# A change to a kernel

A Trainium2 kernel in raw Bass. Each change is traced through the code before it is run; then its result is given, and at the end why.

## The kernel

This version passes the check below. Parts that the changes do not touch are left out, as marked.

~~~python
from contextlib import ExitStack
import numpy as np
import concourse.bass as bass
from concourse import mybir
from concourse.bass import ds
ALU = mybir.AluOpType
ACT = mybir.ActivationFunctionType
F32 = mybir.dt.float32
BF16 = mybir.dt.bfloat16
I32 = mybir.dt.int32
AX = mybir.AxisListType
P = 128
EPS = 1e-5
def wait(eng, sem, value):
    if not (isinstance(value, int) and value <= 0):
        eng.wait_ge(sem, value)
class Steps:
    def __init__(self, eng, sem, unit, per_unit):
        self.eng, self.sem, self.base, self.per_unit, self.n = eng, sem, unit * per_unit, per_unit, 0
# ... lines 20 to 28 left out
        last = dve.bn_stats(stats[:, t, :], X[:, t, :])
# ... lines 30 to 32 left out
        last = dve.bn_aggr(mv[:, t, :], stats[:, t, :])
# ... lines 34 to 43 left out
        last = dve.tensor_scalar(HS[:, t, :], X[:, t, :], mv[:, t, 0:1], rs[:, t:t + 1],
                                 ALU.subtract, ALU.mult)
    last.then_inc(hs_ready, 1)
# ... lines 47 to 55 stand in the diff
    TERMS = [(0, 0), (1, 0), (2, 0), (0, 1), (1, 1), (0, 2)]
# ... lines 57 to 65 left out
    A_FRONT, A_SCM, A_POST = LN_STEPS + 3, 3 * QUARTERS, T + 22
# ... lines 67 to 75 left out
    with ExitStack() as ctx:
        def sb(name, shape, dt=F32):
            return ctx.enter_context(nc.sbuf_tensor(f"{tag}_{name}", shape, dt))
        def sem(name):
            return new_sem(f"ffn_{name}")
# ... lines 81 to 95 left out
        mT = sb("mT", [PARTS * HQ, S], BF16)
# ... lines 97 to 106 stand in the diff
        gt, eq = (qres[:, i * T * E * E:(i + 1) * T * E * E].rearrange("p (t e j) -> p t e j", t=T, e=E) for i in range(2))
# ... lines 108 to 110 left out
        hot, picked = sb("hot", [P, T, 2, E]), sb("picked", [P, T, 2, E])
# ... lines 112 to 118 stand in the diff
        var_ready, sd_ready, hs_ready = sem("var_ready"), sem("sd_ready"), sem("hs_ready")
# ... lines 120 to 127 left out
        sce_filled, probs_ready = sem("sce_filled"), sem("probs_ready")
# ... lines 129 to 136 stand in the diff
        pads_ready, pads_stored = sem("pads_ready"), sem("pads_stored")
# ... lines 138 to 151 stand in the diff
                    b = k * 2 + (START + 1 + odd)
                    turn(b, b + 1, b + 2, b - 1, (START + 1 + odd) % 2)
            for b in range(START + 1 + full // 2 * 2, END + 1):
                turn(b if b < END else None, b + 1 if b + 1 < END else None,
                     b + 2 if b + 2 < END else None, b - 1)
        def parity(unit, offset, par):
            if par is not None:
                return (par + offset) % 2
            return unit % 2 if unit is not None else None
        block = ctx.enter_context(nc.Block())
        @block.sync
        def _(sp):
            def load(a):
                sp.dma_start(X[:, :, :], x_in[a - START].rearrange("(t p) d -> p t d", p=P)).then_inc(x_loaded, 16)
            def stack_half(a, half, par, free):
# ... lines 167 to 171 left out
                for n, (i, j) in enumerate(TERMS):
                    at = slice(n * KPH, (n + 1) * KPH)
                    for to, source in ((QS[par], q_scr[i]), (KS[par], k_scr[j])):
                        sp.dma_start(to[at, heads, :], source.rearrange("(h k) t -> k h t", k=KPH)[:, heads, :]) \
                          .then_inc(half_loaded[half], 16)
            def maxima(a, q, par):
# ... lines 178 to 180 left out
                sp.dma_start(QS[par][K_MAX:K_EXP, q * HQ:(q + 1) * HQ, :],
# ... lines 182 to 189 stand in the diff
                    wait(sp, half_loaded[1], f * HALF)
# ... lines 191 to 204 left out
                        maxima(s, q, par_s)
# ... lines 206 to 211 stand in the diff
            sp.wait_ge(split_stored, 32 * END)
            sp.wait_ge(rows_stored, ROWS * END)
            sp.wait_ge(pads_stored, 16 * E * (nth + 1))
        @block.gpsimd
        def _(pool):
            pool.memset(half[:, :], 0.5).then_inc(init, 1)
            pool.memset(zero[:, :], 0.0).then_inc(init, 1)
            pool.memset(zero_rows[:, :], 0.0).then_inc(init, 1)
            def prepare_stacks(i, done):
                pool.memset(QS[i][0:K_MAX, :, :], 0.0).then_inc(init, 1)
                pool.memset(KS[i][0:K_MAX, :, :], 0.0).then_inc(init, 1)
# ... lines 223 to 232 stand in the diff
# ... lines 233 to 237 left out
            def split_k(a):
# ... lines 239 to 243 left out
# ... lines 244 to 251 stand in the diff
                for t in range(T):
# ... lines 253 to 259 stand in the diff
            def turn(e, s, f, p, par=None):
                if f is not None:
# ... lines 262 to 271 stand in the diff
                    out=xs, out_offset=bass.IndirectOffsetOnAxis(ap=pad_i[:, e:e + 1], axis=0),
                    in_=zero_rows[:, :], in_offset=None).then_inc(pads_stored, 16)
        @block.scalar
        def _(act):
# ... lines 276 to 282 left out
            def evacuate_qk(a):
# ... lines 284 to 289 left out
                act.activation(kf[:, :], SIDE[1][:, :], ACT.Identity, bias=w["k_b"][:, 0:1]).then_inc(k_ready, 1)
# ... lines 291 to 301 stand in the diff
            def pv_out(a, q):
                if q == 0:
                    wait(act, pvT_filled, a * T)
# ... lines 305 to 311 stand in the diff
                        for i in range(g * HQ, (g + 1) * HQ):
                            act.wait_ge(sce_filled, e * SC + i + 1)
                            wait(act, pv_used, e * SC + i - 7)
                            act.activation(PT[:, i % 8, :], SCE[i % 2][:, :], ACT.Exp).then_inc(probs_ready, 1)
# ... lines 316 to 319 left out
                    if e is not None and g % HQ == 0 and g >= HQ:
# ... lines 321 to 327 stand in the diff
# ... lines 328 to 367 left out
            def evacuate_mT(a, q):
                dve.wait_ge(mT_filled, a * QUARTERS + q + 1)
# ... lines 370 to 402 stand in the diff
                    dve.wait_ge(ex_ready, a + 1)
# ... lines 404 to 417 left out
# ... lines 418 to 424 stand in the diff
                if n == 1:
                    s.own(dve.tensor_scalar(small[:, :], small[:, :], 1e-8, None, ALU.add))
                    s.own(dve.reciprocal(small[:, :], small[:, :]))
                if n == 2:
                    s.own(dve.tensor_tensor(comb[:, :, :], comb[:, :, :], per_token, ALU.mult))
                if n < HQ - 1:
                    return
                s.own(dve.tensor_tensor(picked[:, :, :, :], hot[:, :, :, :],
# ... lines 433 to 439 stand in the diff
                    s.own(dve.tensor_tensor(row[:, :, :], prefix,
                                            start_row[:, :].unsqueeze(1).to_broadcast([P, T, E]), ALU.add))
# ... lines 442 to 455 stand in the diff
                s_post = Steps(dve, dve_post, p, A_POST) if p is not None else None
                for g in range(GROUPS):
                    for i in range(g * HQ, (g + 1) * HQ):
                        if s is not None:
                            maximum(s, i)
                        if s is not None and i < 2:
                            evacuate_v(s, parity(s, 1, par), i)
# ... lines 463 to 469 stand in the diff
                        if g % HQ == HQ - 1:
# ... lines 471 to 480 left out
            for i in range(2):
# ... lines 482 to 488 stand in the diff
        @block.tensor
        def _(pe):
# ... lines 491 to 511 left out
            def project_v(a, t):
# ... lines 513 to 515 left out
# ... lines 516 to 522 stand in the diff
                    if t == 1 and first == 0:
                        pe.wait_ge(v_ready, min(a + 3, END) if isinstance(a, int) else a + 3)
                    if t >= 2 and first == 0:
                        pe.wait_ge(ao_ready, a * T + t - 1)
                    for q in (first, first + 1):
                        last = pe.transpose(SIDE[t % 2][:, q * P:(q + 1) * P], PVS[:, q, t * P:(t + 1) * P],
                                            ident[:, :])
# ... lines 530 to 568 stand in the diff
                    for earlier in range(t):
                        last = pe.matmul(to, w["ones_b"][:, :], chosen[:, earlier, :], start=(earlier == 0),
                                         stop=(t == T and earlier == T - 1))
                    if t < T:
# ... lines 573 to 585 stand in the diff
# ... lines 586 to 615 left out
            def turn(e, s, f, p, par=None):
# ... lines 617 to 619 left out
                for g in range(GROUPS):
                    for i in range(g * HQ, (g + 1) * HQ):
                        if e is not None:
                            score(e, i, par_e)
# ... lines 624 to 630 stand in the diff
                        turn_maxima(s, g // HQ - 1)
# ... lines 632 to 634 left out
                if e is not None:
                    for i in range((GROUPS - 1) * HQ, GROUPS * HQ):
# ... lines 637 to 643 stand in the diff
    RUNGS = tokens // P + 1
    PAIRS = 2 * tokens // P
    with ExitStack() as ctx:
        def sb(name, shape, dt=F32):
            return ctx.enter_context(nc.sbuf_tensor(f"{tag}_{name}", shape, dt))
        count, tiles, ends = sb("count", [P, E]), sb("tiles", [P, E]), sb("ends", [P, E])
        above = sb("above", [P, E, RUNGS])
        low, lower = sb("low", [P, E, E]), sb("total", [P, 1])
# ... lines 652 to 654 left out
        expert, first, at = sb("expert", [P, NT]), sb("first", [P, NT]), sb("at", [P, NT])
        step = new_sem("tables_step")
# ... lines 657 to 661 left out
        def _(dve):
# ... lines 663 to 693 left out
# ... lines 694 to 702 stand in the diff
        def sb(name, shape, dt=F32):
# ... lines 704 to 711 stand in the diff
        w1_ready = sem("w1_ready")
# ... lines 713 to 716 left out
        XB, HB, OB = bank[0:2], bank[2:4], bank[6:8]
# ... lines 718 to 731 left out
        def _(sp):
            def load(s, k):
                buf, j = s % 2, k * 2 + s
                at = sp.value_load(tables[0:1, 1, ds(j, 1)], min_val=0, max_val=xs.shape[0] - P)
                wait(sp, xT_filled, j + (BASE - 1))
                sp.dma_start(XN[:, buf, :], xs[ds(at, P), :]).then_inc(x_loaded[buf], 16)
# ... lines 738 to 743 left out
            for buf in range(2):
                sp.wait_ge(y_stored[buf], 16 * (BEFORE[buf] + (NT + 1 - buf) // 2))
        @block.gpsimd
        def _(pool):
            def slot(s, k):
# ... lines 749 to 758 stand in the diff
            def slot(s, k):
                if live(s, k, 1):
                    buf, j = (s - 1) % 2, k * 2 + (s - 1)
# ... lines 762 to 770 left out
        def _(dve):
            def slot(s, k):
                if live(s, k, 0):
# ... lines 774 to 786 stand in the diff
                                      w["b1"][:, ds(e * FC, FC)].unsqueeze(2).to_broadcast([P, FC, P]),
                                      ALU.add).then_inc(h_ready, 1)
                if live(s, k, 2):
                    buf, j = (s - 2) % 2, k * 2 + (s - 2)
# ... lines 791 to 800 left out
        def _(pe):
            def slot(s, k):
                if live(s, k, 0):
# ... lines 804 to 821 stand in the diff
                    e = pe.value_load(tables[0:1, 0, ds(j, 1)], min_val=0, max_val=E - 1)
                    if s == 2:
                        pe.wait_ge(w2_loaded, 48 * (nth + 1))
# ... lines 825 to 831 left out
def combine(nc, new_sem, tag, nth, xr, ys, x_out, routing, dims):
    B, S, D = dims[0:3]
    T = S // P
# ... lines 835 to 837 left out
    with ExitStack() as ctx:
        def sb(name, shape, dt=F32):
            return ctx.enter_context(nc.sbuf_tensor(f"{tag}_{name}", shape, dt))
        def sem(name):
            return new_sem(f"combine_{name}")
# ... lines 843 to 923 left out
def attention_pass(nc, new_sem, tag, xr, ys, x_mid, x_out, bank, ident, ident_b, w, load, routing,
                   B, S, D, H, DK, LSEG):
    T, DC, NSEG, PAIRS = S // P, D // P, S // LSEG, H // 2
# ... lines 927 to 930 left out
    QK = 2 * PAIRS
# ... lines 932 to 940 left out
    ORDER = [item for place in PLACES for item in place]
    COUNT = {"hsT": DC, "qk": QK, "v": T, "sk": T, "mem": U}
    assert len(PLACES) == 2 * SLOTS and len(ORDER) == sum(COUNT.values())
    with ExitStack() as ctx:
        def sb(name, shape, dt=F32):
            return ctx.enter_context(nc.sbuf_tensor(f"{tag}_{name}", shape, dt))
        def sem(name):
            return new_sem(f"{tag}_{name}")
# ... lines 949 to 955 left out
        hsT = sb("hsT", [P, DC, S])
# ... lines 957 to 963 stand in the diff
        SS = sb("SS", [P, 2, H, LSEG])
# ... lines 965 to 976 left out
        la_loaded, gate_exp, gate_step = sem("loaded"), sem("gate_exp"), sem("gate_step")
        low_ready, ex_ready, sqk_ready = sem("low_ready"), sem("ex_ready"), sem("sqk_ready")
# ... lines 979 to 990 left out
        def run_turns(eng, turn):
            turn(None, 0, 1)
            turn(0, 1, 0)
            with eng.Fori(0, (B - 4) // 2) as k:
                for odd in range(2):
                    b = k * 2 + (1 + odd)
                    turn(b, b + 1, (1 + odd) % 2)
            for b in range(1 + (B - 4) // 2 * 2, B):
                turn(b, b + 1 if b + 1 < B else None, b % 2)
# ... lines 1000 to 1051 left out
        def _(act):
# ... lines 1053 to 1055 left out
            def evacuate(kind, i, n, par):
# ... lines 1057 to 1064 left out
                if kind == "v":
                    act.activation(V[par][:, i, :, 0:DK], source.rearrange("p (h v) -> p h v", v=DK),
                                   ACT.Copy).then_inc(drained[kind], 1)
                if kind == "sk":
                    if i == 0:
                        wait(act, filled["mem"], n * U)
# ... lines 1071 to 1078 stand in the diff
                for kind, i in PLACES[place - 1] if place else []:
                    if kind == "qk":
                        exponential(i, n)
            def turn(b, n, par):
# ... lines 1083 to 1114 left out
        def _(dve):
# ... lines 1116 to 1186 left out
            def prepare(place, n, par):
# ... lines 1188 to 1199 stand in the diff
                        if i >= 1:
# ... lines 1201 to 1249 left out
            def project_out(g):
                pe.wait_ge(attT_ready, g + 1)
                for c in range(KC):
                    last = pe.matmul(OB[:, 0:D], attT[:, c, :], w["la_o"][:, c, :],
                                     start=(c == 0), stop=(c == KC - 1))
                last.then_inc(o_filled, 1)
# ... lines 1256 to 1360 left out
def macaron(nc, x, Wq, Wk, Wv, betas, Wo, q_w, q_b, k_w, k_b, v_w, v_b, o_w, o_b,
            router_w, router_b, w1, b1, w2, b2, out):
    B, S, D = x.shape
    E, _, F = w1.shape
    H = 16
    LAT = k_w.shape[1]
    KPH, HD = LAT // H, D // H
    AH, ADK = betas.shape[1], betas.shape[3]
    LSEG = 64
    DC, FC = D // P, F // P
    TOKENS = B * S
    REG = region_rows(TOKENS)
    NT = 2 * TOKENS // P + E - 1
    assert LAT == P and AH * ADK == Wq.shape[1]
    with ExitStack() as ctx:
        def sb(name, shape, dt=F32):
            return ctx.enter_context(nc.sbuf_tensor(name, shape, dt))
        semaphores = {}
        def sem(name):
            if name not in semaphores:
                semaphores[name] = ctx.enter_context(nc.semaphore(name))
            return semaphores[name]
        bank = [ctx.enter_context(nc.psum_tensor(f"bank{i}", [P, 512], F32))[:, :] for i in range(8)]
        ident = sb("ident", [P, P])
        tri = sb("tri", [P, E, E])
        w = {
            "q_w": sb("q_w", [P, DC, LAT]), "k_w": sb("k_w", [P, DC, LAT]), "v_w": sb("v_w", [P, DC, LAT]),
# ... lines 1388 to 1394 stand in the diff
            "rung": sb("rung", [P, B * S // P + 1]), "tile": sb("tile", [P, NT]),
        }
# ... lines 1397 to 1403 stand in the diff
        scratch = [nc.dram_tensor(n, s, BF16, kind="Internal").ap() for n, s in
# ... lines 1405 to 1411 stand in the diff
# ... lines 1412 to 1415 left out
                plain = [
# ... lines 1417 to 1422 left out
# ... lines 1423 to 1429 stand in the diff
                def _(sp):
                    sp.dma_start(q_full[:, :, :], q_w.rearrange("(c p) n -> p c n", p=P)).then_inc(q_full_loaded, 16)
                    for h in range(H):
                        sp.dma_start(w["q_bs"][h * KPH:(h + 1) * KPH, :],
                                     q_b[h * HD:h * HD + KPH].rearrange("(p one) -> p one", one=1)).then_inc(loaded, 16)
# ... lines 1435 to 1454 left out
                def _(dve):
# ... lines 1456 to 1462 left out
                    for c in range(DC):
                        dve.tensor_copy(w["q_w"][:, c, :].rearrange("p (h k) -> p h k", k=KPH),
                                        q_full[:, c, :].rearrange("p (h x) -> p h x", x=HD)[:, :, 0:KPH]).then_inc(made, 1)
                    dve.wait_ge(loaded, QB)
                    dve.tensor_scalar(w["q_bs"][:, :], w["q_bs"][:, :], 1.0 / float(np.sqrt(KPH)), None,
# ... lines 1468 to 1484 stand in the diff
                w["b2"] = inner.enter_context(nc.sbuf_tensor(f"{tag}_b2", [P, E * D], F32))
                def load_w2(sp, part):
                    es = slice(part * E // 2, (part + 1) * E // 2)
                    sp.dma_start(w["w2"][:, :].rearrange("p (e c d) -> p e c d", e=E, c=FC)[:, es, :, :],
                                 w2.rearrange("e (c p) d -> p e c d", p=P)[:, es, :, :]).then_inc(w2_loaded, 16)
                def load(sp):
# ... lines 1491 to 1497 stand in the diff
# ... lines 1498 to 1530 left out
~~~

## The check

Each version is built for the chip and then run in the instruction-level simulator with its race detector on. The run must end, and the outputs must be finite and agree with the reference within bounds. A version can fail by a data race, a semaphore race, a deadlock, NaN or inf, wrong values, a read of memory that it has not written, or a refusal by the build. The simulator fills memory that was never written with NaN and refuses most reads of bytes that still belong to an earlier tile.

## Change 1, to the kernel above

~~~diff
--- before.py
+++ after.py
@@ -47,9 +47,9 @@
 def region_rows(tokens):
     return tokens + P
 def attend_and_route(nc, new_sem, tag, nth, x_in, xr_out, xs, bank, ident, tri, w, scratch, routing, dims,
-                     load_w1):
+                     fold):
     B, S, D, H, HD, KPH, E, F = dims
-    T, DC = S // P, D // P
+    T, DC, FC = S // P, D // P, F // P
     QUARTERS = 4
     HQ = H // QUARTERS
     PARTS = 3
@@ -97,10 +97,8 @@
         PT = sb("PT", [P, 8, S])
         PVS = sb("PVS", [P, QUARTERS, S])
         rec = sb("rec", [P, T, H])
-        AO = sb("AO", [P, T, H * KPH])
+        AO = [sb(f"AO{i}", [P, T, H * KPH]) for i in range(2)]
         aoT = sb("aoT", [P, S])
-        mlaT = sb("mlaT", [P, DC, S])
-        NAT = sb("nat", [P, T, D])
         L = sb("L", [P, T, E])
         pr = sb("pr", [P, T, E])
         small = sb("small", [P, T])
@@ -112,7 +110,7 @@
         row, rows_f, weights = sb("row", [P, T, E]), sb("rows_f", [P, T, 2]), sb("weights", [P, T, 2])
         rows_i = sb("rows_i", [P, T, 2], I32)
         pad_f, pad_i = sb("pad_f", [P, E]), sb("pad_i", [P, E], I32)
-        zero_rows = sb("zero_rows", [P, D])
+        zero_rows = sb("zero_rows", [P, H * KPH])
         zero, half = sb("zero", [P, 1]), sb("half", [P, T])
         pool_carrier = sb("pool_carrier", [P, 1])
         x_loaded, xr_ready, xr_stored = sem("x_loaded"), sem("xr_ready"), sem("xr_stored")
@@ -129,8 +127,6 @@
         pv_used, pvs_ready = sem("pv_used"), sem("pvs_ready")
         pvT_filled, ao_ready = sem("pvT_filled"), sem("ao_ready")
         aoT_filled, aoT_ready = sem("aoT_filled"), sem("aoT_ready")
-        mla_filled, mlaT_ready = sem("mla_filled"), sem("mlaT_ready")
-        nat_filled, nat_ready = sem("nat_filled"), sem("nat_ready")
         router_filled, logits_ready, ex_ready = sem("router_filled"), sem("logits_ready"), sem("ex_ready")
         chosen_ready, prefix_filled, rows_ready, rows_stored = (
             sem("chosen_ready"), sem("prefix_filled"), sem("rows_ready"), sem("rows_stored"))
@@ -138,14 +134,24 @@
         dve_front, dve_scm, dve_post, pool_front = sem("dve_front"), sem("dve_scm"), sem("dve_post"), sem("pool_front")
         xr_half = sem("xr_half")
         dve_pads, carried, rows_out = sem("dve_pads"), sem("carried"), sem("rows_out")
+        owT_filled, owT_ready = sem("owT_filled"), sem("owT_ready")
+        fold_filled, fold_ready = sem("fold_filled"), sem("fold_ready")
+        wide_ready = sem("wide_ready")
+        small_filled, small_ready, folded = sem("small_filled"), sem("small_ready"), sem("folded")
         init = sem("init")
         N_INIT = 9
         INIT = N_INIT * (nth + 1)
         SCE, SIDE, PVB, SCM = bank[0:2], bank[2:4], bank[4], bank[5:8]
-        def run_turns(eng, turn):
+        def run_turns(eng, turn, after_first=None, after_second=None, after_third=None):
             turn(None, None, START, None)
+            if after_first is not None and fold is not None:
+                after_first()
             turn(None, START, START + 1, None)
+            if after_second is not None and fold is not None:
+                after_second()
             turn(START, START + 1, START + 2, None)
+            if after_third is not None and fold is not None:
+                after_third()
             full = B - 3
             with eng.Fori(0, full // 2) as k:
                 for odd in range(2):
@@ -182,8 +188,6 @@
                              m_scr[q].rearrange("(c h) t -> c h t", h=HQ)).then_inc(m_loaded[q], 16)
             def turn(e, s, f, p, par=None):
                 par_s, par_f = parity(s, 1, par), parity(f, 0, par)
-                if e is None and s is not None:
-                    load_w1(sp)
                 if f is not None:
                     sp.wait_ge(xr_ready, f + 1)
                     sp.dma_start(xr_out[f - START].rearrange("(t p) d -> p t d", p=P), XR[:, :, :]).then_inc(xr_stored, 16)
@@ -206,6 +210,8 @@
                 if f is not None:
                     stack_half(f, 1, par_f, (e + 1) * SC if e is not None else None)
             load(START)
+            if fold is not None:
+                fold["load"](sp)
             run_turns(sp, turn)
             sp.wait_ge(xr_stored, 16 * END)
             sp.wait_ge(m_stored, 16 * QUARTERS * END)
@@ -223,10 +229,13 @@
                 pool.wait_ge(init, INIT - N_INIT + done + 2)
                 pool.memset(KS[i][K_MAX:K_EXP, :, :], 1.0).then_inc(init, 1)
                 pool.wait_ge(init, INIT - N_INIT + done + 3)
+            if fold is not None:
+                pool.tensor_copy(fold["o_b_wide"][:, :, :], w["o_b"][:, :].unsqueeze(2).to_broadcast([P, DC, P])) \
+                    .then_inc(wide_ready, 1)
             prepare_stacks(0, 3)
             if nth == 0:
                 pool.memset(pool_carrier[:, :], 0.0).then_inc(carried, 1)
-                pool.memset(NAT[:, 0, 0:1], 0.0).then_inc(rows_out, 1)
+                pool.memset(AO[0][:, 0, 0:1], 0.0).then_inc(rows_out, 1)
             nothing = zero[:, :].to_broadcast([P, S])
             def residual(a):
                 pool.wait_ge(hs_ready, a + 1)
@@ -244,8 +253,8 @@
                 s.own(pool.tensor_tensor(k3[:, 1, :], kres[:, :], nothing, ALU.add))
                 pool.tensor_tensor(k3[:, 2, :], kres[:, :], k3[:, 1, :], ALU.subtract).then_inc(k3_ready, 1)
                 s.end()
-            def send_rows(a):
-                pool.wait_ge(nat_ready, (a + 1) * 2)
+            def send_rows(a, par):
+                pool.wait_ge(ao_ready, (a + 1) * T)
                 pool.wait_ge(rows_ready, a + 1)
                 pool.wait_ge(rows_out, a + 1)
                 pool.tensor_tensor(pool_carrier[:, :], zero[:, :], zero[:, :], ALU.add).then_inc(carried, 1)
@@ -253,7 +262,7 @@
                     for n in range(2):
                         pool.indirect_dma_start(
                             out=xs, out_offset=bass.IndirectOffsetOnAxis(ap=rows_i[:, t, n:n + 1], axis=0),
-                            in_=NAT[:, t, :], in_offset=None).then_inc(rows_stored, 16)
+                            in_=AO[par][:, t, :], in_offset=None).then_inc(rows_stored, 16)
                 pool.wait_ge(carried, a + 2)
                 pool.wait_ge(rows_stored, (a + 1) * ROWS)
                 pool.tensor_tensor(pool_carrier[:, :], zero[:, :], zero[:, :], ALU.add).then_inc(rows_out, 1)
@@ -262,10 +271,16 @@
                     residual(f)
                     split_k(f)
                 if p is not None:
-                    send_rows(p)
+                    send_rows(p, parity(p, 1, par))
                 if s is None and p is None:
                     prepare_stacks(1, 6)
-            run_turns(pool, turn)
+            def complete_biases():
+                pool.wait_ge(small_ready, 1)
+                pool.wait_ge(fold["b_loaded"], 16)
+                pool.tensor_tensor(w["logit_b"][:, :], fold["small"][:, E:2 * E], w["router_b"][:, :],
+                                   ALU.add).then_inc(folded, 1)
+                pool.tensor_tensor(w["b1"][:, :], w["b1"][:, :], fold["small"][:, 2 * E:], ALU.add).then_inc(folded, 1)
+            run_turns(pool, turn, after_second=complete_biases)
             pool.wait_ge(pads_ready, nth + 1)
             for e in range(E):
                 pool.indirect_dma_start(
@@ -291,11 +306,6 @@
             def evacuate_aoT(a):
                 act.wait_ge(aoT_filled, a + 1)
                 act.activation(aoT[:, :], SIDE[0][:, :], ACT.Copy).then_inc(aoT_ready, 1)
-            def evacuate_mla(a):
-                for c in range(DC):
-                    act.wait_ge(mla_filled, a * DC + c + 1)
-                    act.activation(mlaT[:, c, :], SIDE[1 - c][:, :], ACT.Identity,
-                                   bias=w["o_b"][:, c:c + 1]).then_inc(mlaT_ready, 1)
             def router_exp(a):
                 act.wait_ge(logits_ready, a + 1)
                 act.activation(L[:, :, :], L[:, :, :], ACT.Exp).then_inc(ex_ready, 1)
@@ -305,7 +315,7 @@
                 act.wait_ge(pv_used, a * SC + (q + 1) * PER_Q)
                 act.activation(PVS[:, q, :], PVB[:, :], ACT.Copy).then_inc(pvs_ready, 1)
             FRONT = {0: root, 4: evacuate_hsT, 5: evacuate_qk}
-            POST = {3: evacuate_aoT, 7: evacuate_mla, 9: router_exp}
+            POST = {3: evacuate_aoT, 7: router_exp}
             def turn(e, s, f, p, par=None):
                 for g in range(GROUPS):
                     if e is not None:
@@ -321,7 +331,15 @@
                         pv_out(e, g // HQ - 1)
                 if e is not None:
                     pv_out(e, QUARTERS - 1)
-            run_turns(act, turn)
+            def evacuate_folds():
+                act.wait_ge(owT_filled, 1)
+                act.activation(fold["owT"][:, :, :].rearrange("p c k -> p (c k)"), SCE[0][:, 0:D], ACT.Copy).then_inc(owT_ready, 1)
+                for e in range(E):
+                    act.wait_ge(fold_filled, e + 1)
+                    act.activation(w["w1"][:, e * F:(e + 1) * F], SCE[(e + 1) % 2][:, 0:F], ACT.Copy).then_inc(fold_ready, 1)
+                act.wait_ge(small_filled, 1)
+                act.activation(fold["small"][:, :], PVB[:, 0:E * (2 + FC)], ACT.Copy).then_inc(small_ready, 1)
+            run_turns(act, turn, after_first=evacuate_folds)
         @block.vector
         def _(dve):
             def evacuate_v(a, par, n):
@@ -370,33 +388,25 @@
                 wait(dve, m_stored, (a * QUARTERS + q) * 16)
                 dve.tensor_copy(mT[:, :], SCM[max_slot(q) % 3].bitcast(BF16)[0:PARTS * HQ, 0:S]).then_inc(scm_drained, 1)
             def divide(ts):
-                def piece(a, s, n):
+                def piece(a, s, n, par):
                     for t in ts[n - 2:n - 1] if n >= 2 else ():
                         dve.wait_ge(pvT_filled, a * T + t + 1)
                         out = SIDE[t % 2][:, :].rearrange("p (h c) -> p h c", c=PV_W)
                         s.own(dve.reciprocal(rec[:, t, :], out[:, :, KPH]))
-                        dve.tensor_tensor(AO[:, t, :].rearrange("p (h k) -> p h k", k=KPH), out[:, :, 0:KPH],
+                        dve.tensor_tensor(AO[par][:, t, :].rearrange("p (h k) -> p h k", k=KPH), out[:, :, 0:KPH],
                                           rec[:, t, :].unsqueeze(2).to_broadcast([P, H, KPH]),
                                           ALU.mult).then_inc(ao_ready, 1)
                 return piece
-            def natural(a, s, step):
-                if step == 2:
-                    dve.wait_ge(rows_out, a + 1)
-                for n in (step - 2,) if step >= 2 else ():
-                    dve.wait_ge(nat_filled, a * 2 + n + 1)
-                    dve.tensor_tensor(NAT[:, 2 * n:2 * n + 2, :], SIDE[1 - n][:, :].rearrange("p (t d) -> p t d", d=D),
-                                      w["o_b_row"][:, :].unsqueeze(1).to_broadcast([P, 2, D]),
-                                      ALU.add).then_inc(nat_ready, 1)
             per_token = small[:, :].unsqueeze(2).to_broadcast([P, T, E])
-            def logits(a, s, n):
+            def logits(a, s, n, par):
                 if n < HQ - 1:
                     return
                 dve.wait_ge(router_filled, a + 1)
                 s.own(dve.tensor_tensor(L[:, :, :], SIDE[1][:, 0:T * E].rearrange("p (t e) -> p t e", e=E),
-                                        w["router_b"][:, :].unsqueeze(1).to_broadcast([P, T, E]), ALU.add))
+                                        w["logit_b"][:, :].unsqueeze(1).to_broadcast([P, T, E]), ALU.add))
                 s.own(dve.tensor_reduce(small[:, :], L[:, :, :], AX.X, ALU.max))
                 dve.tensor_tensor(L[:, :, :], L[:, :, :], per_token, ALU.subtract).then_inc(logits_ready, 1)
-            def rank_experts(a, s, n):
+            def rank_experts(a, s, n, par):
                 if n == 0:
                     return
                 if n == 1:
@@ -418,7 +428,7 @@
                 dve.tensor_scalar(chosen[:, :, :], rank[:, :, :], 1.5, None, ALU.is_lt).then_inc(chosen_ready, 1)
                 for n in range(2):
                     dve.tensor_scalar(hot[:, :, n, :], rank[:, :, :], float(n), None, ALU.is_equal)
-            def weigh_experts(a, s, n):
+            def weigh_experts(a, s, n, par):
                 if n == 0:
                     s.own(dve.scalar_tensor_tensor(comb[:, :, :], rank[:, :, :], 1.5, pr[:, :, :], ALU.is_lt, ALU.mult))
                     s.own(dve.tensor_reduce(small[:, :], comb[:, :, :], AX.X, ALU.add))
@@ -433,7 +443,7 @@
                                         comb[:, :, :].unsqueeze(2).to_broadcast([P, T, 2, E]), ALU.mult))
                 s.own(dve.tensor_reduce(weights[:, :, :], picked[:, :, :, :], AX.X, ALU.add))
                 s.own(dve.tensor_scalar(CW[:, ds((a - START) * T, T), :], weights[:, :, :], OUT_SCALE, None, ALU.mult))
-            def place(a, s, n):
+            def place(a, s, n, par):
                 if n == 0:
                     dve.wait_ge(prefix_filled, a + 1)
                     prefix = SIDE[0][:, 0:T * E].rearrange("p (t e) -> p t e", e=E)
@@ -442,14 +452,15 @@
                     s.own(dve.tensor_tensor(start_row[:, :], start_row[:, :], SIDE[0][:, T * E:(T + 1) * E], ALU.add))
                 if n != 2:
                     return
+                dve.wait_ge(rows_out, a + 1)
                 s.own(dve.tensor_tensor(picked[:, :, :, :], hot[:, :, :, :],
                                         row[:, :, :].unsqueeze(2).to_broadcast([P, T, 2, E]), ALU.mult))
                 s.own(dve.tensor_reduce(rows_f[:, :, :], picked[:, :, :, :], AX.X, ALU.add))
                 s.own(dve.tensor_scalar(ROW[:, ds((a - START) * T, T), :], rows_f[:, :, :], 0.0, None, ALU.add))
                 dve.tensor_copy(rows_i[:, :, :], rows_f[:, :, :]).then_inc(rows_ready, 1)
             FRONT = {0: variance, 1: normalise, 6: split_q}
-            POST = {1: divide((0, 1)), 2: divide((2, 3)), 8: natural, 9: logits, 10: rank_experts,
-                    11: weigh_experts, 13: place}
+            POST = {1: divide((0, 1)), 2: divide((2, 3)), 7: logits, 8: rank_experts,
+                    9: weigh_experts, 12: place}
             def turn(e, s, f, p, par=None):
                 s_scm = Steps(dve, dve_scm, s, A_SCM) if s is not None else None
                 s_front = Steps(dve, dve_front, f, A_FRONT) if f is not None else None
@@ -463,7 +474,7 @@
                         if f is not None and g in FRONT:
                             FRONT[g](f, s_front, i % HQ)
                         if p is not None and g in POST:
-                            POST[g](p, s_post, i % HQ)
+                            POST[g](p, s_post, i % HQ, parity(p, 1, par))
                     if s is not None:
                         if g % HQ == 0 and g >= 1:
                             evacuate_mT(s, g // HQ - 1)
@@ -482,7 +493,9 @@
                 last = dve.memset(V[i][:, :, :, KPH:KPH + 1], 1.0)
             s.own(last)
             s.own(dve.tensor_copy(start_row[:, :], w["region"][:, :]))
-            run_turns(dve, turn)
+            def await_biases():
+                dve.wait_ge(folded, 2)
+            run_turns(dve, turn, after_third=await_biases)
             s.own(dve.tensor_tensor(pad_f[:, :], start_row[:, :], w["partition"][:, 0:1].to_broadcast([P, E]), ALU.add))
             dve.tensor_copy(pad_i[:, :], pad_f[:, :]).then_inc(pads_ready, 1)
             s.end()
@@ -516,7 +529,7 @@
                 if t == T - 1:
                     last.then_inc(v_filled, 1)
             def turn_pv(ts):
-                def piece(a, n):
+                def piece(a, n, par):
                     t, first = ts[n // 2], n % 2 * 2
                     if n == 0:
                         pe.wait_ge(pvs_ready, (a + 1) * QUARTERS)
@@ -530,39 +543,22 @@
                     if first:
                         last.then_inc(pvT_filled, 1)
                 return piece
-            def turn_ao(a, t):
+            def turn_ao(a, t, par):
                 if t == 0:
                     pe.wait_ge(ao_ready, (a + 1) * T)
-                last = pe.transpose(SIDE[0][:, t * P:(t + 1) * P], AO[:, t, :], ident[:, :])
+                last = pe.transpose(SIDE[0][:, t * P:(t + 1) * P], AO[par][:, t, :], ident[:, :])
                 if t == T - 1:
                     last.then_inc(aoT_filled, 1)
-            def release_ao(a, n):
+            def release_ao(a, n, par):
                 if n == 0:
                     pe.wait_ge(aoT_ready, a + 1)
-            def project_out(a, c):
-                if c == 0:
-                    pe.wait_ge(aoT_ready, a + 1)
-                if c < DC:
-                    pe.matmul(SIDE[1 - c][:, :], w["o_w"][:, c * P:(c + 1) * P], aoT[:, :],
-                              start=True, stop=True).then_inc(mla_filled, 1)
-            def natural(a, t):
-                if t % 2 == 0:
-                    pe.wait_ge(mlaT_ready, a * DC + t // 2 + 1)
-                last = pe.matmul(SIDE[1 - t // 2][:, (t % 2) * D:(t % 2 + 1) * D], aoT[:, t * P:(t + 1) * P],
-                                 w["o_w"][:, :], start=True, stop=True)
-                if t % 2:
-                    last.then_inc(nat_filled, 1)
-            def router(a, t):
-                if t == 0:
-                    pe.wait_ge(nat_ready, a * 2 + 1)
-                for c in range(DC):
-                    last = pe.matmul(SIDE[1][:, t * E:(t + 1) * E], mlaT[:, c, t * P:(t + 1) * P],
-                                     w["router_w"][:, c, :], start=(c == 0), stop=(c == DC - 1))
+            def router(a, t, par):
+                last = pe.matmul(SIDE[1][:, t * E:(t + 1) * E], aoT[:, t * P:(t + 1) * P], w["logit_w"][:, :],
+                                 start=True, stop=True)
                 if t == T - 1:
                     last.then_inc(router_filled, 1)
-            def prefix(a, n):
+            def prefix(a, n, par):
                 if n == 0:
-                    pe.wait_ge(nat_ready, a * 2 + 2)
                     pe.wait_ge(chosen_ready, a + 1)
                 for t in (0, 1) if n == 0 else (n + 1,):
                     to = SIDE[0][:, t * E:(t + 1) * E]
@@ -573,13 +569,13 @@
                         last = pe.matmul(to, w["before_b"][:, :], chosen[:, t, :], start=(t == 0), stop=True)
                 if n == HQ - 1:
                     last.then_inc(prefix_filled, 1)
-            def release_post(a, n):
+            def release_post(a, n, par):
                 if n == 0:
                     pe.wait_ge(logits_ready, a + 1)
                     pe.wait_ge(rows_ready, a + 1)
             FRONT = {4: turn_hs, 5: project_qk, 6: release_front, 15: project_v}
-            POST = {1: turn_pv((0, 1)), 2: turn_pv((2, 3)), 3: turn_ao, 4: release_ao, 7: project_out,
-                    8: natural, 9: router, 12: prefix, 14: release_post}
+            POST = {1: turn_pv((0, 1)), 2: turn_pv((2, 3)), 3: turn_ao, 4: release_ao, 7: router,
+                    11: prefix, 14: release_post}
             def score_for_max(a, i, par):
                 n = score_slot(i)
                 if i % (SC // 2) == 0:
@@ -624,7 +620,7 @@
                         if s is not None:
                             score_for_max(s, i, par_s)
                         if p is not None and g in POST:
-                            POST[g](p, i % HQ)
+                            POST[g](p, i % HQ, parity(p, 1, par))
                         if f is not None and g in FRONT:
                             FRONT[g](f, i % HQ)
                     if s is not None and g % HQ == 0 and g >= 1:
@@ -637,7 +633,33 @@
                         weigh(e, i, par_e)
                 if s is not None:
                     turn_maxima(s, QUARTERS - 1)
-            run_turns(pe, turn)
+            def fold_weights():
+                for c in range(DC):
+                    last = pe.transpose(SCE[0][:, c * P:(c + 1) * P], w["o_w"][:, c * P:(c + 1) * P], ident[:, :])
+                last.then_inc(owT_filled, 1)
+                pe.wait_ge(owT_ready, 1)
+                pe.wait_ge(wide_ready, 1)
+                for at, left in ((0, fold["owT"]), (E, fold["o_b_wide"])):
+                    for c in range(DC):
+                        pe.matmul(PVB[:, at:at + E], left[:, c, :], w["router_w"][:, c, :], start=(c == 0), stop=(c == DC - 1))
+                for e in range(E):
+                    if e % (E // 2) == 0:
+                        pe.wait_ge(fold["w1_loaded"][e // (E // 2)], 16)
+                    wait(pe, fold_ready, e - 1)
+                    for c in range(DC):
+                        last = pe.matmul(SCE[(e + 1) % 2][:, 0:F], fold["owT"][:, c, :], fold["w1"][:, e, c, :],
+                                         start=(c == 0), stop=(c == DC - 1))
+                    last.then_inc(fold_filled, 1)
+                    for f in range(FC):
+                        at = 2 * E + e * FC + f
+                        for c in range(DC):
+                            last = pe.matmul(PVB[:, at:at + 1], fold["w1"][:, e, c, f * P:(f + 1) * P],
+                                             w["o_b"][:, c:c + 1], start=(c == 0), stop=(c == DC - 1))
+                last.then_inc(small_filled, 1)
+            def release_folds():
+                pe.wait_ge(fold_ready, E)
+                pe.wait_ge(small_ready, 1)
+            run_turns(pe, turn, after_first=fold_weights, after_second=release_folds)
 def tile_tables(nc, new_sem, tag, nth, w, tri, routing, tokens, E, NT, load):
     REG = region_rows(tokens)
     start_row, tables, ROW, IDX = (routing[n] for n in ("start_row", "tables", "ROW", "IDX"))
@@ -694,9 +716,9 @@
             s.end()
 def experts(nc, new_sem, tag, nth, xs, ys, bank, ident, w, loaded, load_rest, routing, dims, NT):
     B, S, D, H, HD, KPH, E, F = dims
-    DC, FC = D // P, F // P
+    FC = F // P
     tables = routing["tables"]
-    w1_loaded, w2_loaded, b_loaded = loaded
+    w2_loaded = loaded
     BASE = nth * NT
     STAGES = 3
     with ExitStack() as ctx:
@@ -704,8 +726,8 @@
             return ctx.enter_context(nc.sbuf_tensor(f"{tag}_{name}", shape, dt))
         def sem(name):
             return new_sem(f"moe_{name}")
-        XN, XT = sb("xn", [P, 2, D]), sb("xT", [P, 2, DC, P])
-        W1 = sb("w1t", [P, 2, DC * F])
+        XN, XT = sb("xn", [P, 2, P]), sb("xT", [P, 2, P])
+        W1 = sb("w1t", [P, 2, F])
         Hb, GT = sb("hb", [P, 2, FC, P]), sb("gT", [P, 2, FC, P])
         Y = sb("y", [P, 2, D])
         x_loaded, xT_filled, xT_ready = [sem("x_loaded0"), sem("x_loaded1")], sem("xT_filled"), sem("xT_ready")
@@ -749,10 +771,8 @@
                 if live(s, k, 0):
                     buf, j = s % 2, k * 2 + s
                     e = pool.value_load(tables[0:1, 0, ds(j, 1)], min_val=0, max_val=E - 1)
-                    if s == 0:
-                        pool.wait_ge(w1_loaded, 16 * (nth + 1))
                     wait(pool, h_filled, j + (BASE - 1))
-                    pool.tensor_copy(W1[:, buf, :], w["w1"][:, ds(e * (DC * F), DC * F)]).then_inc(w1_ready, 1)
+                    pool.tensor_copy(W1[:, buf, :], w["w1"][:, ds(e * F, F)]).then_inc(w1_ready, 1)
             run_slots(pool, slot)
         @block.scalar
         def _(act):
@@ -774,13 +794,10 @@
                     buf, j = s % 2, k * 2 + s
                     dve.wait_ge(xT_filled, j + (BASE + 1))
                     wait(dve, h_filled, j + (BASE - 1))
-                    dve.tensor_copy(XT[:, buf, :, :].rearrange("p c t -> p (c t)"),
-                                    XB[buf][:, 0:D]).then_inc(xT_ready, 1)
+                    dve.tensor_copy(XT[:, buf, :], XB[buf][:, 0:P]).then_inc(xT_ready, 1)
                 if live(s, k, 1):
                     buf, j = (s - 1) % 2, k * 2 + (s - 1)
                     e = dve.value_load(tables[0:1, 0, ds(j, 1)], min_val=0, max_val=E - 1)
-                    if s == 1:
-                        dve.wait_ge(b_loaded, 16)
                     wait(dve, gT_ready, j + (BASE - 1))
                     dve.wait_ge(h_filled, j + (BASE + 1))
                     dve.tensor_tensor(Hb[:, buf, :, :], HB[buf].rearrange("p (f t) -> p f t", t=P),
@@ -804,18 +821,15 @@
                     buf, j = s % 2, k * 2 + s
                     pe.wait_ge(x_loaded[buf], (k + ((s - buf) // 2 + BEFORE[buf] + 1)) * 16)
                     wait(pe, xT_ready, j + (BASE - 1))
-                    for c in range(DC):
-                        last = pe.transpose(XB[buf][:, c * P:(c + 1) * P], XN[:, buf, c * P:(c + 1) * P], ident[:, :])
-                    last.then_inc(xT_filled, 1)
+                    pe.transpose(XB[buf][:, 0:P], XN[:, buf, :], ident[:, :]).then_inc(xT_filled, 1)
                 if live(s, k, 1):
                     buf, j = (s - 1) % 2, k * 2 + (s - 1)
                     pe.wait_ge(w1_ready, j + (BASE + 1))
                     wait(pe, h_ready, j + (BASE - 1))
                     pe.wait_ge(xT_ready, j + (BASE + 1))
                     for f in range(FC):
-                        for c in range(DC):
-                            last = pe.matmul(HB[buf][:, f * P:(f + 1) * P], W1[:, buf, c * F + f * P:c * F + (f + 1) * P],
-                                             XT[:, buf, c, :], start=(c == 0), stop=(c == DC - 1))
+                        last = pe.matmul(HB[buf][:, f * P:(f + 1) * P], W1[:, buf, f * P:(f + 1) * P], XT[:, buf, :],
+                                         start=True, stop=True)
                     last.then_inc(h_filled, 1)
                 if live(s, k, 2):
                     buf, j = (s - 2) % 2, k * 2 + (s - 2)
@@ -957,7 +971,6 @@
         qk = [sb(f"qk{i}", [P, QK, S]) for i in range(2)]
         sqk = [sb(f"sqk{i}", [P, QK, S]) for i in range(2)]
         low = sb("low", [P, 2, S])
-        ex = sb("ex", [P, 2, S])
         sk = sb("sk", [P, T, HK])
         V = [sb(f"V{i}", [P, T, H, VW]) for i in range(2)]
         MEM = [sb(f"MEM{i}", [P, NSEG, PAIRS, VW]) for i in range(2)]
@@ -1071,8 +1084,7 @@
                     act.activation(sk[:, i, :], source, ACT.Copy).then_inc(drained[kind], 1)
             def exponential(i, n):
                 act.wait_ge(low_ready, n * QK + i + 1)
-                wait(act, sqk_ready, n * QK + i - 1)
-                act.activation(ex[:, i % 2, :], low[:, i % 2, :], ACT.Exp).then_inc(ex_ready, 1)
+                act.activation(low[:, i % 2, :], low[:, i % 2, :], ACT.Exp).then_inc(ex_ready, 1)
             def prepare(place, n, par):
                 for kind, i in PLACES[place][1 if place % 2 == 0 else 0:]:
                     evacuate(kind, i, n, par)
@@ -1188,12 +1200,12 @@
                 for kind, i in PLACES[place - 1] if place else []:
                     if kind == "qk":
                         dve.wait_ge(ex_ready, n * QK + i + 1)
-                        dve.scalar_tensor_tensor(sqk[par][:, i, :], qk[par][:, i, :], 0.0, ex[:, i % 2, :],
+                        dve.scalar_tensor_tensor(sqk[par][:, i, :], qk[par][:, i, :], 0.0, low[:, i % 2, :],
                                                  ALU.max, ALU.add).then_inc(sqk_ready, 1)
                 for kind, i in PLACES[place]:
                     if kind == "qk":
                         dve.wait_ge(drained["qk"], n * QK + i + 1)
-                        wait(dve, ex_ready, n * QK + i - 1)
+                        wait(dve, sqk_ready, n * QK + i - 1)
                         dve.tensor_scalar(low[:, i % 2, :], qk[par][:, i, :], 0.0, None, ALU.min).then_inc(low_ready, 1)
                     if kind == "mem":
                         dve.wait_ge(filled["mem"], n * U + i + 1)
@@ -1388,7 +1400,7 @@
             "q_bs": sb("q_bs", [P, 1]), "k_b": sb("k_b", [P, 1]), "v_b": sb("v_b", [P, LAT]),
             "o_w": sb("o_w", [P, D]), "o_b": sb("o_b", [P, DC]),
             "b1": sb("b1", [P, E * FC]), "router_w": sb("router_w", [P, DC, E]), "router_b": sb("router_b", [P, E]),
-            "o_b_row": sb("o_b_row", [P, D]),
+            "logit_b": sb("logit_b", [P, E]), "w1": sb("folded_w1", [P, E * F]),
             "ident_b": sb("ident_b", [P, P], BF16), "ones_b": sb("ones_b", [P, P], BF16),
             "before_b": sb("before_b", [P, P], BF16),
             "region": sb("region", [P, E]), "partition": sb("partition", [P, 1]),
@@ -1397,7 +1409,7 @@
         x1 = nc.dram_tensor("x1", (B, S, D), F32, kind="Internal").ap()
         x2 = nc.dram_tensor("x2", (B, S, D), F32, kind="Internal").ap()
         xr = nc.dram_tensor("xr", (B, S, D), F32, kind="Internal").ap()
-        xs = nc.dram_tensor("routed_rows", (E * REG, D), F32, kind="Internal").ap()
+        xs = nc.dram_tensor("routed_rows", (E * REG, LAT), F32, kind="Internal").ap()
         ys = nc.dram_tensor("expert_rows", (NT * P, D), F32, kind="Internal").ap()
         routing = {"ROW": sb("ROW", [P, TOKENS // P, 2]), "IDX": sb("IDX", [P, TOKENS // P, 2], I32), "CW": sb("CW", [P, TOKENS // P, 2]),
                    "start_row": sb("start_row", [P, E]), "tables": sb("tables", [P, 2, NT], I32)}
@@ -1405,7 +1417,7 @@
                    (("q_parts", (3, P, S)), ("k_parts", (3, P, S)), ("m_parts", (4, 3 * H // 4, S)))]
         loaded, q_full_loaded, made, zeroed, diag = (
             sem("loaded"), sem("q_full_loaded"), sem("made"), sem("zeroed"), sem("diag"))
-        w1_loaded, w2_loaded, b_loaded = sem("w1_loaded"), sem("w2_loaded"), sem("b_loaded")
+        w2_loaded = sem("w2_loaded")
         def load_and_make():
             with ExitStack() as inner:
                 q_full = inner.enter_context(nc.sbuf_tensor("q_full", [P, DC, D], F32))
@@ -1423,7 +1435,6 @@
                     (w["o_b"][:, 1:2], o_b[P:2 * P].rearrange("(p one) -> p one", one=1)),
                     (w["router_w"][:, :, :], router_w.rearrange("(c p) n -> p c n", p=P)),
                     (w["router_b"][:, :], router_b.partition_broadcast(P)),
-                    (w["o_b_row"][:, :], o_b.partition_broadcast(P)),
                 ]
                 QB = 16 * (len(plain) + H)
                 @block.sync
@@ -1468,17 +1479,30 @@
                                       ALU.mult).then_inc(made, 1)
                     dve.wait_ge(made, 5 + DC + 1)
         dims = (B, S, D, H, HD, KPH, E, F)
+        small = sb("folded_small", [P, E * (2 + FC)])
+        w["logit_w"] = small[:, 0:E]
         def attend_and_apply_experts(tag, nth, x_in):
-            with nc.sbuf_tensor(f"{tag}_w1", [P, E * DC * F], F32) as room:
-                w["w1"] = room
-                def load_w1(sp):
-                    sp.dma_start(room[:, :].rearrange("p (e c f) -> p e c f", e=E, c=DC),
-                                 w1.rearrange("e (c p) f -> p e c f", p=P)).then_inc(w1_loaded, 16)
-                    if nth == 0:
+            def attend(fold):
+                attend_and_route(nc, sem, tag, nth, x_in, xr, xs, bank, ident, tri, w, scratch, routing, dims, fold)
+            if nth == 0:
+                with ExitStack() as inner:
+                    raw = inner.enter_context(nc.sbuf_tensor("w1", [P, E, DC, F], F32))
+                    fold = {"w1": raw, "small": small, "b_loaded": sem("b_loaded"),
+                            "w1_loaded": [sem("w1_loaded0"), sem("w1_loaded1")],
+                            "owT": inner.enter_context(nc.sbuf_tensor("owT", [P, DC, LAT], F32)),
+                            "o_b_wide": inner.enter_context(nc.sbuf_tensor("o_b_wide", [P, DC, P], F32))}
+                    def load(sp):
                         sp.dma_start(w["b1"][:, :], b1.rearrange("e (c p) -> p (e c)", p=P),
-                                     allow_slow_non_contiguous=True).then_inc(b_loaded, 16)
-                attend_and_route(nc, sem, tag, nth, x_in, xr, xs, bank, ident, tri, w, scratch, routing, dims, load_w1)
-                tiles_of_experts(tag, nth)
+                                     allow_slow_non_contiguous=True).then_inc(fold["b_loaded"], 16)
+                        for half in range(2):
+                            es = slice(half * E // 2, (half + 1) * E // 2)
+                            sp.dma_start(raw[:, es, :, :], w1.rearrange("e (c p) f -> p e c f", p=P)[:, es, :, :]) \
+                              .then_inc(fold["w1_loaded"][half], 16)
+                    fold["load"] = load
+                    attend(fold)
+            else:
+                attend(None)
+            tiles_of_experts(tag, nth)
         def tiles_of_experts(tag, nth):
             with ExitStack() as inner:
                 w["w2"] = inner.enter_context(nc.sbuf_tensor(f"{tag}_w2", [P, E * FC * D], F32))
@@ -1491,7 +1515,7 @@
                     load_w2(sp, 0)
                     sp.dma_start(w["b2"][:, :], b2.rearrange("e d -> (e d)").partition_broadcast(P)).then_inc(w2_loaded, 16)
                 tile_tables(nc, sem, tag + "t", nth, w, tri, routing, TOKENS, E, NT, load)
-                experts(nc, sem, tag + "m", nth, xs, ys, bank, ident, w, (w1_loaded, w2_loaded, b_loaded),
+                experts(nc, sem, tag + "m", nth, xs, ys, bank, ident, w, w2_loaded,
                         lambda sp: load_w2(sp, 1), routing, dims, NT)
         load_and_make()
         attend_and_apply_experts("f1", 0, x)
~~~

### Trace

1. Hunks in order.
- `attend_and_route`: `load_w1` becomes `fold`, and `FC` is added.
- AO becomes two tensors; mlaT and NAT go. `zero_rows` narrows to H*KPH.
- Semaphores: mla/nat go; owT, fold, wide, small and `folded` arrive.
- `run_turns` gets hooks after turns 1, 2 and 3.
- SP: `load_w1` moves to `fold["load"]`, before the turns.
- Pool: writes `o_b_wide`, memsets AO[0], sends AO[par], runs `complete_biases`.
- Act: `evacuate_mla` goes, `router_exp` moves to 7, `evacuate_folds` is added.
- DVE: `natural` goes, the `rows_out` wait moves to `place`, groups are 7/8/9/12, `await_biases` is added.
- PE: `project_out` and `natural` go, router moves to 7 and prefix to 11; `fold_weights` and `release_folds` are added.
- Experts: rows of 128, W1 of F.
- Attention: `ex` goes and `low` is exponentiated in place.
- `macaron`: folded tensors, narrower xs, new loads.

2. Algebra of the fold. The two chunks of `o_b` give DC=2, D=256. `owT[:, c, :]` is o_w chunk c transposed, [d, LAT]. `matmul(PVB[:, at:at + E], left[:, c, :], w["router_w"][:, c, :])` is therefore o_w @ router_w at columns 0..E-1. With every column of `o_b_wide` equal to o_b, columns E..2E-1 hold o_b @ router_w on every partition. SCE gets owTᵀ @ w1[e], [LAT, F]. Column 2E+e*FC+f gets w1ᵀ o_b for chunk f, matching b1's `p (e c)` order. The values are right.

3. Does one PVB group disturb another? The Trainium skill's PSUM page says a first matmul clears the written-bits over the bank but leaves the data. Each PVB group runs c=0 then c=1 before the next starts; the SCE group is in another bank. Nothing accumulates across a clear.

4. SCE hand-over. The transposes fill SCE[0], `owT_filled`=1; act copies to owT, `owT_ready`=1; PE waits for it. e=0 writes SCE[1] with no wait. e=1 writes SCE[0], which is already drained. e=2 writes SCE[1] after `fold_ready`>=1, meaning e=0 is copied. The last, e=E-1, waits E-2. Act waits e+1 each time. `w1_loaded[0]` is awaited at e=0 and `w1_loaded[1]` at E/2, 16 from one DMA each. The bank order holds.

5. Can the hooks meet a live bank or a cycle? Turn 1 has only f: SIDE work. Turn 2 has s and f: SCM and SIDE. `score` and `weigh` need e, so begin in turn 3, after `release_folds` waits `fold_ready`>=E and `small_ready`>=1. Act evacuates right after its own turn 1, so PE's fold loop always has a partner. Pool waits `small_ready` after turn 2, DVE waits `folded`>=2 after turn 3. Each wait points to work placed earlier on its producer, so no cycle forms.

6. Who writes the new names first? `small[:, 0:E]` is copied by act before PE's first router (turn 4). `logit_b` is written by Pool, then DVE waits `folded` before turn 4. `b1` is loaded by SP (`b_loaded` 16), then added in place by Pool; experts read it in a later block. `o_b_wide` is covered by `wide_ready`. Pool operands are all SBUF, which GpSimd needs.

7. Removed waits on SIDE. Router now writes SIDE[1] at g=7, where `project_out` c=0 wrote SIDE[1] before, also behind `release_front`. Without f, SIDE[1] was last read by `divide`, and `turn_ao` waits `ao_ready` (a+1)*T. aoT is covered by `release_ao`. Prefix writes SIDE[0] at 11; its earlier owners, aoT and q among them, were released by g=6. `release_post` still waits `logits_ready` and `rows_ready` before `project_v`. These bank reuses close.

8. Group order: logits 7, exp 7, rank 8, weigh 9, prefix 11, place 12. PE at g=11 waits `chosen_ready` from DVE's g=8, which needs act's g=7 exp; act there needs scores and weighs PE has issued before g=11. Own-step counts: `natural` had no `s.own`, and the others keep theirs, so A_POST = T + 22 still fits.

9. AO reuse. parity(p, 1, par) on DVE, PE and Pool gives the same half: in the loop par is e's parity and p=e-1. divide(a) overwrites what send_rows(a-2) reads. place(a-1) waited `rows_out`>=a; the seed makes 1 and each send adds one, so a means sends through a-2 finished, with `rows_stored` awaited inside. For a=2: place(1) waits 2, send 0 done. PE's read of AO at a-2 precedes `router_filled`, which DVE waited on. `rows_i` is guarded by the same wait.

10. The seed memset on AO[0][:, 0, 0:1]: divide(START) writes it without waiting `rows_out` first; place(START) waits only afterwards. Is it ordered? The memset precedes residual(START) and split_k(START) on Pool; their `k3_ready` feeds the stacks, scores, PV and finally `pvT_filled`, which divide waits on. The skill gives GpSimd strict FIFO, each core finishing its share before the next instruction, so completion of the later one covers the memset. This is the thinnest ordering in the change, but a chain exists.

11. Attention `low`: dve writes low[i%2], act exponentiates after `low_ready`, dve reads after `ex_ready`, and item i waits `sqk_ready` n*QK+i-1, i.e. item i-2's read. i=2, n=0: waits 1, item 0's. The sqk of the previous place precedes the new lows on DVE, so one or two qk items per place progress. Three in a place would block; PLACES is left out, so that stays unjudged.

12. Experts: H*KPH=LAT=128, so AO rows, `zero_rows`, xs, XN and `xT` all have width 128. `W1[:, buf, f*P:...]` is [LAT, 128], rhs [LAT, tokens]; Hb adds the folded b1. W1 reuse waits `h_filled` j-1 as needed. `loaded` is now the bare `w2_loaded`, passed so. `QB` follows len(plain).

13. Space: E*F*4 more is permanent, with raw w1 only in the first attend; NAT, mlaT, ex, `o_b_row` and half of W1 leave. The total cannot be formed, since E and F are not printed.

14. Weighing: no fault follows from the printed lines. The riskiest new access is AO[0] written by `divide` after Pool's memset, closed by the Pool FIFO chain through `k3_ready` to `pvT_filled`; the double-buffered AO is closed by `dve.wait_ge(rows_out, a + 1)` in `place`. The residual risks are unseen space and PLACES. The forecast is that it passes.

Verdict before the run: it passes the check (chance of passing: 77 in 100).

### Result

The version passed the check. It also gave the right result on a Trainium2 chip.

## Why change 1 passed

A near version failed with a data race:

~~~text
RaceCondition: Single-core race (core 0)
WRITE(la_low) without proper synchronization with prior op READ(la_low) which is DVE instruction #1463, but this WRITE is only synchronized with DVE instructions through #1462.
Prior Instruction I-10722 : DVE TensorScalarPtr wait:S[la_ex_ready]>=1 out=[dt.float32@la_sqk0_set:[[4096, 128], [1, 512]]] in=[dt.float32@la_qk0_set:[[4096, 128], [1, 512]], 0, dt.float32@la_low_set:[[1024, 128], [1, 512]]] op0=AluOpType.max reverse0=False op1=AluOpType.add reverse1=False apply_transpose=False is_tensor_scalar_addr=False is_scalar_tensor_tensor=True is_tensor_tensor_scan=False negate_second_output=False  update:S[la_sqk_ready]++1
[cut]
~~~

From that version to this one:

~~~diff
--- before.py
+++ after.py
@@ -1206,5 +1206,5 @@
                     if kind == "qk":
                         dve.wait_ge(drained["qk"], n * QK + i + 1)
-                        wait(dve, ex_ready, n * QK + i - 1)
+                        wait(dve, sqk_ready, n * QK + i - 1)
                         dve.tensor_scalar(low[:, i % 2, :], qk[par][:, i, :], 0.0, None, ALU.min).then_inc(low_ready, 1)
                     if kind == "mem":
~~~

The place that could most easily have broken is `low` in the attention pass. Change 1 drops `ex`, so ScalarE exponentiates `low[:, i % 2, :]` in place and the `scalar_tensor_tensor` into `sqk` on VectorE now reads `low` itself. The next write of the same half is `dve.tensor_scalar(low[:, i % 2, :], ...)` for item i+2, also on VectorE.

With the old `wait(dve, ex_ready, n * QK + i - 1)`, that write knows only that item i's exponential is finished, not that VectorE's own later read of `low` is. The near version kept that line, and the message says so: a WRITE of `la_low` against a prior READ that is "DVE instruction #1463", while the write is "only synchronized with DVE instructions through #1462". The named read waits `S[la_ex_ready]>=1` and increments `la_sqk_ready`.

The passing line, `wait(dve, sqk_ready, n * QK + i - 1)`, waits for that increment: for n=0, i=2 the value is 1, item 0's read. The deciding rule comes from the message: program order on VectorE does not order a read before a later write of the same bytes; a wait on the reader's completion does. In the kernel before the change the sum read `ex`, so the `ex_ready` wait covered all readers of `low`.

The trace in hindsight. The forecast was right. Step 11 decided it: it found the in-place `low`, the `sqk_ready` wait and the value 1 at i=2, n=0, which is the line the near run shows to be needed.

Step 10's use of GpSimd order holds by the Trainium skill's GPSIMD page: consecutive instructions are no barrier between the cores, but each core starts the next instruction only after its own share of the one before, and an instruction completes only when all eight cores are done. The completion that `k3_ready` reports therefore covers the earlier memset.

Step 11's doubt about PLACES rested on left-out lines; the run ended, so no deadlock arose there. Step 13's open space total is settled by the build.

To carry over. When a scratch buffer is removed and a result is kept in place in its input, find the buffer's new last reader and check that a wait or an explicit drain before the next overwrite covers that reader's completion, even when reader and writer share VectorE.
